# Three-slot buffers for adjacency and node features, a uniform software pipeline with a reordered stage list, and in-place residual and output updates in the two-layer GAT kernel

A Trainium2 kernel in raw Bass, reviewed for correctness before it was run.

## The reference

~~~python
import numpy as np
import jax
import jax.numpy as jnp
def _softmax(x, axis=-1):
    return jax.nn.softmax(x, axis=axis)
def _gelu(x):
    return jax.nn.gelu(x, approximate=True)
def _silu(x):
    return jax.nn.silu(x)
def _sigmoid(x):
    return jax.nn.sigmoid(x)
def _layernorm(x, axis=-1, eps=1e-05):
    m = jnp.mean(x, axis=axis, keepdims=True)
    v = jnp.var(x, axis=axis, keepdims=True)
    return (x - m) / jnp.sqrt(v + eps)
def _scatter_add(tgt, idx, src, axis=0):
    return tgt.at[idx].add(src)
def _segment_sum(src, seg, n):
    return jax.ops.segment_sum(src, seg, n)
kernel_name = 'mk_adj_preln_d2_adj_r2_321b0d'
def setup_inputs(seed: int=0):
    np.random.seed(seed)
    _w = jnp.asarray
    def _rec_inputs():
        import jax
        import jax.numpy as jnp
        _gk = jax.random.key(seed)
        x = -0.0002928 + 1 * jax.random.normal(jax.random.fold_in(_gk, 1), (8, 1024, 128), jnp.float32)
        _a = jax.random.bernoulli(jax.random.fold_in(_gk, 2), 0.015625, (8, 1024, 1024))
        adj = _a.astype(jnp.int32)
        return (x, adj)
    x, adj = _rec_inputs()
    def _L0_gnn_setup():
        import jax, jax.numpy as jnp
        import numpy as np
        IN_F = 128
        OUT_F = 128
        ALPHA = 0.2
        def _xavier(key, shape, gain=1.414):
            fan_in, fan_out = (shape[0], shape[1])
            limit = gain * np.sqrt(6.0 / (fan_in + fan_out))
            return jax.random.uniform(key, shape, jnp.float32, -limit, limit)
        key = jax.random.key(seed)
        k1, k2, k3, k4 = jax.random.split(key, 4)
        B, N = (8, 1024)
        h = jax.random.normal(k1, (B, N, IN_F), jnp.float32)
        adj = jax.random.randint(k2, (B, N, N), 0, 2, jnp.int32)
        W = _xavier(k3, (IN_F, OUT_F))
        a = _xavier(k4, (2 * OUT_F, 1))
        return {'h': h, 'adj': adj, 'W': W, 'a': a}
    _L0_gnn_all = _L0_gnn_setup()
    _L0_gnn_in = {k: v for k, v in _L0_gnn_all.items() if k in ('W', 'a')}
    del _L0_gnn_all
    def _L1_gnn_setup():
        import jax, jax.numpy as jnp
        import numpy as np
        NEG_INF = -1000000000.0
        LEAKY_SLOPE = 0.2
        key = jax.random.key(seed)
        k1, k2, k3, k4 = jax.random.split(key, 4)
        B, N, D_in, D_out = (8, 1024, 128, 128)
        x = jax.random.normal(k1, (B, N, D_in), dtype=jnp.float32)
        adj_matrix = jax.random.randint(k2, (B, N, N), 0, 2, dtype=jnp.int32)
        W = jax.random.normal(k3, (D_out, D_in), dtype=jnp.float32) / np.sqrt(D_in)
        a = jax.random.normal(k4, (1, 2 * D_out), dtype=jnp.float32) / np.sqrt(2 * D_out)
        return {'x': x, 'adj_matrix': adj_matrix, 'W': W, 'a': a}
    _L1_gnn_all = _L1_gnn_setup()
    _L1_gnn_in = {k: v for k, v in _L1_gnn_all.items() if k in ('W', 'a')}
    del _L1_gnn_all
    return {'x': x, 'adj': adj, 'L0_gnn_W': _L0_gnn_in['W'], 'L0_gnn_a': _L0_gnn_in['a'], 'L1_gnn_W': _L1_gnn_in['W'], 'L1_gnn_a': _L1_gnn_in['a']}
def reference(x, adj, L0_gnn_W, L0_gnn_a, L1_gnn_W, L1_gnn_a):
    import jax
    import jax.numpy as jnp
    def _L0_gnn_ref(h, adj, W, a):
        import jax, jax.numpy as jnp
        import numpy as np
        IN_F = 128
        OUT_F = 128
        ALPHA = 0.2
        def _xavier(key, shape, gain=1.414):
            fan_in, fan_out = (shape[0], shape[1])
            limit = gain * np.sqrt(6.0 / (fan_in + fan_out))
            return jax.random.uniform(key, shape, jnp.float32, -limit, limit)
        Wh = jnp.einsum('bni,io->bno', h, W)
        a1 = a[:OUT_F, 0]
        a2 = a[OUT_F:, 0]
        e1 = Wh @ a1
        e2 = Wh @ a2
        e = e1[:, :, None] + e2[:, None, :]
        e = jnp.where(e > 0, e, ALPHA * e)
        neg = jnp.float32(-9000000000000000.0)
        scores = jnp.where(adj > 0, e, neg)
        attention = jax.nn.softmax(scores, axis=2)
        h_prime = jnp.einsum('bnm,bmo->bno', attention, Wh)
        return jax.nn.elu(h_prime)
    def _L1_gnn_ref(x, adj_matrix, W, a):
        import jax, jax.numpy as jnp
        import numpy as np
        NEG_INF = -1000000000.0
        LEAKY_SLOPE = 0.2
        h = jnp.einsum('bnd,od->bno', x, W)
        D = h.shape[-1]
        a_left, a_right = (a[0, :D], a[0, D:])
        e = (h @ a_left)[:, :, None] + (h @ a_right)[:, None, :]
        e = jnp.where(e > 0, e, LEAKY_SLOPE * e)
        e = jnp.where(adj_matrix == 0, NEG_INF, e)
        alpha = jax.nn.softmax(e, axis=-1)
        return jnp.einsum('bij,bjd->bid', alpha, h)
    h = jnp.maximum(_layernorm(x, axis=-1), 0.0)
    x = x + _L0_gnn_ref(h, adj, L0_gnn_W, L0_gnn_a)
    h = jnp.maximum(_layernorm(x, axis=-1), 0.0)
    x = x + _L1_gnn_ref(h, adj, L1_gnn_W, L1_gnn_a)
    return x
_drawn_inputs = setup_inputs
def setup_inputs(seed=0):
    import zlib
    import numpy as np
    out = dict(_drawn_inputs(seed))
    spreads = {}
    factors = {}
    for name, (base, spread) in spreads.items():
        noise = np.random.default_rng([zlib.crc32(name.encode()), seed]).standard_normal(out[name].shape)
        drawn = base * np.exp(spread * noise) if base else spread * noise
        out[name] = jnp.asarray(drawn.astype(out[name].dtype))
    for name, factor in factors.items():
        out[name] = (out[name] * factor).astype(out[name].dtype)
    return out
~~~

## The kernel before

This version passed the check below.

~~~python
from contextlib import ExitStack
import concourse.bass as bass
from concourse import mybir
P = 128
F32 = mybir.dt.float32
I32 = mybir.dt.int32
ALU = mybir.AluOpType
ACT = mybir.ActivationFunctionType
AX_X = mybir.AxisListType.X
SLOPE = 0.2
EPS = 1e-5
EMPTY = 2.0 ** -112
Q_SCALE = 2.0 ** 80
def gat_two_layers(nc, x, adj, w0, w0t, a0, w1, w1t, a1, out):
    B, T, _, N = adj.shape
    D = x.shape[2]
    C = D + 1
    E = D + 2
    BANK = 512
    NB = 3
    LAST = 2 * B - 1
    TAKE_AFTER = 4
    bank_of = [(i // NB, i % NB) for i in range(T)]
    tiles_in = [NB, NB, T - 2 * NB]
    xv = x.rearrange("b (p t) d -> b p (t d)", t=T)
    ov = out.rearrange("b (p t) d -> b p (t d)", t=T)
    with ExitStack() as ctx:
        def sb(name, shape, dt=F32):
            return ctx.enter_context(nc.sbuf_tensor(name, shape, dt))
        def ps(name, shape):
            return ctx.enter_context(nc.psum_tensor(name, shape, F32))
        def sem(name):
            return ctx.enter_context(nc.semaphore(name))
        ident = sb("ident", [P, P])
        neg_half = sb("neg_half", [P, T])
        neg_one = sb("neg_one", [P, 1])
        gate = sb("gate", [P, 1])
        act_gate = sb("act_gate", [P, 1])
        w_ext = sb("w_ext", [P, 2, E])
        w_tr = sb("w_tr", [P, 2, D])
        a_cols = sb("a_cols", [P, 2, 2])
        adj_sb = sb("adj_sb", [P, 2 * T * N], I32)
        x0 = sb("x0", [P, 2 * T * D])
        x1 = sb("x1", [P, 2 * T * D])
        stats = sb("stats", [P, T, 6])
        mean2 = sb("mean2", [P, T])
        mdiff = sb("mdiff", [P, T])
        m2sum = sb("m2sum", [P, T])
        negmean = sb("negmean", [P, T])
        shift = sb("shift", [P, T])
        between = sb("between", [P, T])
        vareps = sb("vareps", [P, T])
        rstd = sb("rstd", [P, T])
        xn = sb("xn", [P, T, D])
        hT = sb("hT", [P, T * P])
        hsum = sb("hsum", [P, 1])
        wh = sb("wh", [P, 2, T, C])
        ecol = sb("ecol", [P, T, 2])
        emax = sb("emax", [P, 1])
        cmax = sb("cmax", [P, 1])
        zrow = sb("zrow", [P, T])
        args = sb("args", [P, 3, T])
        sqr = sb("sqr", [P, 2, 3, T])
        row_r = sb("row_r", [P, 2, N])
        uniform = sb("uniform", [P, 2, C])
        pbuf = sb("pbuf", [P, T, N])
        accs = sb("accs", [P, T, C])
        rec = sb("rec", [P, T])
        hp = sb("hp", [P, T, D])
        x0m = sb("x0m", [P, T * D])
        ex = sb("ex", [P, T * D])
        outb = sb("outb", [P, T * D])
        acc = ps("acc", [P, NB, BANK])
        prj = ps("prj", [P, NB, BANK])
        tp = ps("tp", [P, 2 * BANK])
        USUM = prj[:, NB - 1, tiles_in[-1] * E:tiles_in[-1] * E + D]
        w_in = sem("w_in")
        x_in = sem("x_in")
        x_second = sem("x_second")
        adj_in = [sem(f"adj_in{t}") for t in range(T)]
        const_set = sem("const_set")
        wa_done = sem("wa_done")
        wext_ready = sem("wext_ready")
        bn_done = sem("bn_done")
        halves_done = sem("halves_done")
        mean_ready = sem("mean_ready")
        vareps_ready = sem("vareps_ready")
        rstd_ready = sem("rstd_ready")
        shift_ready = sem("shift_ready")
        xn_ready = sem("xn_ready")
        tr_done = sem("tr_done")
        hT_ready = sem("hT_ready")
        prj_done = sem("prj_done")
        e_copied = sem("e_copied")
        wh_ready = sem("wh_ready")
        emax_ready = sem("emax_ready")
        emax_spread = sem("emax_spread")
        cmax_ready = sem("cmax_ready")
        z_ready = sem("z_ready")
        args_ready = sem("args_ready")
        sqr_ready = sem("sqr_ready")
        q_ready = sem("q_ready")
        r_spread = sem("r_spread")
        row_ready = sem("row_ready")
        p_ready = sem("p_ready")
        p_used = sem("p_used")
        acc_done = sem("acc_done")
        acc_copied = sem("acc_copied")
        rec_ready = sem("rec_ready")
        hp_ready = sem("hp_ready")
        x0m_ready = sem("x0m_ready")
        ex_ready = sem("ex_ready")
        elu_ready = sem("elu_ready")
        x1_ready = sem("x1_ready")
        out_ready = sem("out_ready")
        out_stored = sem("out_stored")
        def wait_x(eng, b):
            if isinstance(b, int) and b < 2:
                eng.wait_ge((x_in, x_second)[b], 16)
            else:
                eng.wait_ge(x_in, 16 * b)
        def x_at(buf, b):
            return buf[:, bass.ds((b % 2) * (T * D), T * D)]
        def x3_at(buf, b):
            return x_at(buf, b).rearrange("p (t d) -> p t d", t=T)
        def schedule(eng, stage, peel_in, peel_out):
            def pair(k):
                stage(2 * k + 1, 1, 0, k + 1, (1, k - 1), 1, None, [(2 * k + 3, 0, k + 2)])
                stage(2 * k + 2, 0, 1, k, (0, k + 1), 0, None, [(2 * k + 4, 1, k + 1)])
            peel_in()
            stage(0, 0, 0, 0, None, 0, None, None)
            stage(1, 1, 0, 1, (0, 0), 1, [(2, 1, 0)], [(3, 0, 2)])
            stage(2, 0, 1, 0, (0, 1), 0, None, [(4, 1, 1)], catch_up=True)
            pair(1)
            with eng.Fori(2, B - 2) as k:
                pair(k)
            stage(LAST - 2, 1, 0, B - 1, (1, B - 3), 1, None, None)
            stage(LAST - 1, 0, 1, B - 2, (0, B - 1), 1, [(LAST, 1, B - 1)], None)
            stage(LAST, 1, 1, B - 1, (1, B - 2), None, None, None)
            peel_out()
        block = ctx.enter_context(nc.Block())
        @block.sync
        def _(sp):
            def load_x(b):
                sp.dma_start(x_at(x0, b), xv[b]).then_inc(x_in, 16)
            def load_adj(b, t):
                sp.dma_start(adj_sb[:, bass.ds((b % 2) * (T * N) + t * N, N)],
                             adj[b, t]).then_inc(adj_in[t], 16)
            def store(b):
                sp.wait_ge(out_ready, b + 1)
                sp.dma_start(ov[b], outb[:, :]).then_inc(out_stored, 16)
            def later_loads(k):
                sp.wait_ge(x1_ready, k + 1)
                load_x(k + 2)
            def later_adj(k):
                for t in range(T):
                    sp.wait_ge(p_ready, 8 * (2 * k + 2) + t + 1)
                    load_adj(k + 2, t)
            load_x(0)
            sp.dma_start(x_at(x0, 1), xv[1]).then_inc(x_second, 16)
            for l, (w, wt, a) in enumerate(((w0, w0t, a0), (w1, w1t, a1))):
                sp.dma_start(w_tr[:, l, :], wt).then_inc(w_in, 16)
                sp.dma_start(a_cols[:, l, :], a).then_inc(w_in, 16)
                sp.dma_start(w_ext[:, l, 0:D], w).then_inc(w_in, 16)
            for t in range(T):
                load_adj(0, t)
            for t in range(T):
                sp.wait_ge(adj_in[t], 16)
                load_adj(1, t)
            later_loads(0)
            later_adj(0)
            with sp.Fori(1, B - 2) as k:
                later_loads(k)
                store(k - 1)
                later_adj(k)
            for b in range(B - 3, B):
                store(b)
            sp.wait_ge(out_stored, 16 * B)
        @block.gpsimd
        def _(pool):
            def normaliser(m):
                pool.wait_ge(vareps_ready, m + 1)
                if not isinstance(m, int) or m > 0:
                    pool.wait_ge(xn_ready, T * m)
                nc.gpsimd.tensor_tensor(rstd[:, :], vareps[:, :], neg_half[:, :],
                                        ALU.pow).then_inc(rstd_ready, 1)
                pool.wait_ge(rstd_ready, m + 1)
                nc.gpsimd.tensor_tensor(shift[:, :], negmean[:, :], rstd[:, :],
                                        ALU.mult).then_inc(shift_ready, 1)
            def epilogue(e, l, b):
                if l == 0:
                    if not isinstance(b, int) or b > 0:
                        pool.wait_ge(elu_ready, b)
                    wait_x(pool, b)
                    nc.gpsimd.tensor_tensor(x0m[:, :], x_at(x0, b),
                                            neg_one[:, 0:1].to_broadcast([P, T * D]),
                                            ALU.add).then_inc(x0m_ready, 1)
                pool.wait_ge(rec_ready, e + 1)
                if l == 1:
                    pool.wait_ge(x1_ready, b + 2 if not isinstance(b, int) else min(b + 2, B))
                    if isinstance(b, int) and b == B - 1:
                        pool.wait_ge(out_ready, b)
                elif isinstance(b, int) and b == 1:
                    pool.wait_ge(x1_ready, 1)
                elif not isinstance(b, int) or b > 1:
                    pool.wait_ge(out_ready, b - 1)
                nc.gpsimd.tensor_tensor(hp[:, :, :], accs[:, :, 0:D],
                                        rec[:, :].unsqueeze(2).to_broadcast([P, T, D]),
                                        ALU.mult).then_inc(hp_ready, 1)
                if l == 1:
                    if not isinstance(b, int) or b > 0:
                        pool.wait_ge(out_stored, 16 * b)
                    pool.wait_ge(hp_ready, e + 1)
                    nc.gpsimd.tensor_tensor(outb[:, :], hp[:, :, :].rearrange("p t d -> p (t d)"),
                                            x_at(x1, b),
                                            ALU.add).then_inc(out_ready, 1)
            def setup():
                nc.gpsimd.memset(ident[:, :], 0.0).then_inc(const_set, 1)
                pool.wait_ge(const_set, 1)
                nc.gpsimd.affine_select(out=ident[:, :], in_=ident[:, :],
                                        compare_op=ALU.not_equal, fill=1.0, base=0,
                                        pattern=[[-1, P]], channel_multiplier=1).then_inc(const_set, 1)
                nc.gpsimd.memset(neg_half[:, :], -0.5).then_inc(const_set, 1)
                nc.gpsimd.memset(neg_one[:, :], -1.0).then_inc(const_set, 1)
                nc.gpsimd.memset(uniform[:, :, D:C], EMPTY * N).then_inc(const_set, 1)
                pool.wait_ge(const_set, 5)
                normaliser(0)
                normaliser(1)
            def stage(n, g, l, b, epi, prep, norm_now, norm_next, catch_up=False):
                if epi is not None:
                    epilogue(n - 1, *epi)
                for item in (norm_now or []) + (norm_next or []):
                    normaliser(item[0])
            def last():
                epilogue(LAST, 1, B - 1)
            schedule(pool, stage, setup, last)
        @block.scalar
        def _(act):
            def normalise(m, l, b):
                if not isinstance(m, int) or m > 0:
                    act.wait_ge(tr_done, m)
                act.wait_ge(shift_ready, m + 1)
                nc.scalar.activation(act_gate[:, :], shift[:, 0:1], ACT.Copy)
                src = x3_at(x1 if l else x0, b)
                for t in range(T):
                    nc.scalar.activation(xn[:, t, :], src[:, t, :], ACT.Relu,
                                         bias=shift[:, t:t + 1],
                                         scale=rstd[:, t:t + 1]).then_inc(xn_ready, 1)
            def copy_hT(m):
                act.wait_ge(tr_done, m + 1)
                nc.scalar.activation(hT[:, :], tp[:, :], ACT.Copy,
                                     accum_out=hsum[:, :]).then_inc(hT_ready, 1)
            def exps(m, g):
                act.wait_ge(args_ready, m + 1)
                nc.scalar.activation(sqr[:, g, :, :], args[:, :, :], ACT.Exp).then_inc(sqr_ready, 1)
                act.wait_ge(sqr_ready, m + 1)
                nc.scalar.mul(wh[:, g, :, D], sqr[:, g, 1, :], Q_SCALE).then_inc(q_ready, 1)
            def scale_wh(m, g, tiles):
                act.wait_ge(q_ready, m + 1)
                for t in tiles:
                    k, s = bank_of[t]
                    nc.scalar.activation(wh[:, g, t, 0:D], prj[:, k, s * E:s * E + D], ACT.Copy,
                                         scale=wh[:, g, t, D:C]).then_inc(wh_ready, 1)
            def copy_row(m, g):
                act.wait_ge(r_spread, m + 1)
                nc.scalar.activation(row_r[:, g, :], tp[:, :], ACT.Copy).then_inc(row_ready, 1)
            def elu_exp(e, b):
                act.wait_ge(hp_ready, e + 1)
                if not isinstance(b, int) or b > 0:
                    act.wait_ge(elu_ready, b)
                nc.scalar.activation(ex[:, :], hp[:, :, :].rearrange("p t d -> p (t d)"),
                                     ACT.Exp).then_inc(ex_ready, 1)
            def rows(m, g):
                exps(m, g)
                scale_wh(m, g, range(4))
                copy_row(m, g)
                scale_wh(m, g, range(4, T))
            def setup():
                normalise(0, 0, 0)
                copy_hT(0)
                normalise(1, 0, 1)
                rows(0, 0)
                copy_hT(1)
            def stage(n, g, l, b, epi, prep, norm_now, norm_next, catch_up=False):
                if catch_up:
                    copy_hT(n + 1)
                if epi is not None and epi[0] == 0:
                    elu_exp(n - 1, epi[1])
                if norm_now:
                    normalise(*norm_now[0])
                    copy_hT(n + 1)
                if prep is not None:
                    rows(n + 1, 1 - g)
                if norm_next:
                    normalise(*norm_next[0])
                    if not norm_now:
                        copy_hT(n + 2)
            schedule(act, stage, setup, lambda: None)
        @block.vector
        def _(dve):
            def statistics(m, l, b):
                if l:
                    dve.wait_ge(x1_ready, b + 1)
                else:
                    wait_x(dve, b)
                nc.vector.memset(gate[:, :], 0.0)
                src = x3_at(x1 if l else x0, b)
                for t in range(T):
                    st = nc.vector.bn_stats(stats[:, t, :], src[:, t, :])
                st.then_inc(bn_done, 1)
            def moments(m):
                dve.wait_ge(bn_done, m + 1)
                if not isinstance(m, int) or m > 0:
                    dve.wait_ge(shift_ready, m)
                nc.vector.tensor_tensor(mdiff[:, :], stats[:, :, 1], stats[:, :, 4],
                                        ALU.subtract).then_inc(halves_done, 1)
                nc.vector.scalar_tensor_tensor(m2sum[:, :], stats[:, :, 2], D * EPS, stats[:, :, 5],
                                               ALU.add, ALU.add).then_inc(halves_done, 1)
                nc.vector.tensor_tensor(mean2[:, :], stats[:, :, 1], stats[:, :, 4],
                                        ALU.add).then_inc(halves_done, 1)
                dve.wait_ge(halves_done, 3 * m + 3)
                nc.vector.scalar_tensor_tensor(between[:, :], mdiff[:, :], 0.25, mdiff[:, :],
                                               ALU.mult, ALU.mult).then_inc(mean_ready, 1)
                nc.vector.tensor_scalar(negmean[:, :], mean2[:, :], -0.5, None,
                                        ALU.mult).then_inc(mean_ready, 1)
                dve.wait_ge(mean_ready, 2 * m + 2)
                nc.vector.scalar_tensor_tensor(vareps[:, :], m2sum[:, :], 1.0 / D, between[:, :],
                                               ALU.mult, ALU.add).then_inc(vareps_ready, 1)
            def copy_e(m, g):
                dve.wait_ge(prj_done, m + 1)
                full = prj[:, 0:2, 0:NB * E].rearrange("p b (s e) -> p b s e", e=E)[:, :, :, D:E]
                nc.vector.tensor_copy(ecol[:, 0:2 * NB, :].rearrange("p (b s) e -> p b s e", b=2),
                                      full).then_inc(e_copied, 1)
                part = prj[:, 2, 0:tiles_in[2] * E].rearrange("p (s e) -> p s e", e=E)[:, :, D:E]
                nc.vector.tensor_copy(ecol[:, 2 * NB:T, :], part).then_inc(e_copied, 1)
                nc.vector.tensor_scalar(uniform[:, g, 0:D], USUM, EMPTY, None,
                                        ALU.mult).then_inc(e_copied, 1)
                dve.wait_ge(e_copied, 3 * m + 3)
                nc.vector.tensor_reduce(emax[:, :], ecol[:, :, 1], AX_X, ALU.max).then_inc(emax_ready, 1)
            def exp_args(m):
                dve.wait_ge(emax_spread, m + 1)
                nc.vector.tensor_reduce(cmax[:, :], tp[:, 0:P], AX_X, ALU.max).then_inc(cmax_ready, 1)
                dve.wait_ge(cmax_ready, m + 1)
                nc.vector.tensor_scalar(zrow[:, :], ecol[:, :, 0], cmax[:, 0:1], 0.0, ALU.add,
                                        ALU.max).then_inc(z_ready, 1)
                nc.vector.tensor_scalar(args[:, 0, :], ecol[:, :, 1], cmax[:, 0:1], 1.0 - SLOPE,
                                        ALU.subtract, ALU.mult)
                nc.vector.tensor_scalar(args[:, 1, :], ecol[:, :, 1], cmax[:, 0:1], SLOPE,
                                        ALU.subtract, ALU.mult)
                dve.wait_ge(z_ready, m + 1)
                nc.vector.tensor_scalar(args[:, 2, :], zrow[:, :], SLOPE - 1.0, None,
                                        ALU.mult).then_inc(args_ready, 1)
            def mask(n, g, l, b, t):
                if l == 0:
                    dve.wait_ge(adj_in[t], 16 * (b + 1))
                if (not isinstance(n, int) or n > 0) and t in (0, 3):
                    dve.wait_ge(p_used, T * (n - 1) + (3 if t == 0 else TAKE_AFTER + 1))
                if t == 0:
                    dve.wait_ge(row_ready, n + 1)
                nc.vector.scalar_tensor_tensor(
                    pbuf[:, t, :], row_r[:, g, :], sqr[:, g, 0, t:t + 1],
                    adj_sb[:, bass.ds((b % 2) * (T * N) + t * N, N)],
                    ALU.max, ALU.min).then_inc(p_ready, 1)
            def copy_acc(e, g, k):
                if k == 0 and not (isinstance(e, int) and e == 0):
                    dve.wait_ge(hp_ready, e)
                if k < 2:
                    dve.wait_ge(acc_done, 2 * e + k + 1)
                else:
                    dve.wait_ge(p_used, 8 * e + 8)
                w = tiles_in[k]
                nc.vector.tensor_tensor(
                    accs[:, k * NB:k * NB + w, :],
                    acc[:, k, 0:w * C].rearrange("p (s c) -> p s c", c=C),
                    uniform[:, g, :].unsqueeze(1).to_broadcast([P, w, C]),
                    ALU.add).then_inc(acc_copied, 1)
            def take_acc(e, g):
                for k in range(NB):
                    copy_acc(e, g, k)
                dve.wait_ge(acc_copied, NB * e + NB)
                nc.vector.reciprocal(rec[:, :], accs[:, :, D]).then_inc(rec_ready, 1)
            def elu_half(b):
                dve.wait_ge(ex_ready, b + 1)
                dve.wait_ge(x0m_ready, b + 1)
                nc.vector.scalar_tensor_tensor(ex[:, :], ex[:, :], 1.0, x0m[:, :], ALU.min,
                                               ALU.add).then_inc(elu_ready, 1)
            def elu_rest(b):
                dve.wait_ge(elu_ready, b + 1)
                if not isinstance(b, int) or b > 1:
                    dve.wait_ge(out_ready, b - 1)
                nc.vector.scalar_tensor_tensor(
                    x_at(x1, b), hp[:, :, :].rearrange("p t d -> p (t d)"), 0.0, ex[:, :],
                    ALU.max, ALU.add).then_inc(x1_ready, 1)
            def elu_residual(b):
                elu_half(b)
                elu_rest(b)
            def setup():
                statistics(0, 0, 0)
                moments(0)
                dve.wait_ge(wa_done, 1)
                nc.vector.tensor_copy(w_ext[:, :, D:E],
                                      prj[:, 0, 0:4].rearrange("p (l e) -> p l e", l=2)
                                      ).then_inc(wext_ready, 1)
                statistics(1, 0, 1)
                moments(1)
                copy_e(0, 0)
                exp_args(0)
            def stage(n, g, l, b, epi, prep, norm_now, norm_next, catch_up=False):
                def elu():
                    if epi is not None and epi[0] == 0:
                        elu_residual(epi[1])
                def norms(items):
                    for item in items or []:
                        statistics(*item)
                        moments(item[0])
                def masks(*tiles):
                    for t in tiles:
                        mask(n, g, l, b, t)
                masks(*range(TAKE_AFTER + 1))
                if epi is not None:
                    take_acc(n - 1, 1 - g)
                masks(5)
                if norm_now:
                    elu()
                    norms(norm_now)
                    masks(6, 7)
                    copy_e(n + 1, 1 - g)
                    exp_args(n + 1)
                    norms(norm_next)
                elif catch_up:
                    masks(6)
                    elu()
                    copy_e(n + 1, 1 - g)
                    masks(7)
                    exp_args(n + 1)
                    norms(norm_next)
                else:
                    if prep is not None:
                        copy_e(n + 1, 1 - g)
                    masks(6)
                    if prep is not None:
                        exp_args(n + 1)
                    elu()
                    norms(norm_next)
                    masks(7)
            schedule(dve, stage, setup, lambda: take_acc(LAST, 1))
        @block.tensor
        def _(pe):
            def transposes(m):
                pe.wait_ge(xn_ready, T * m + T)
                if not isinstance(m, int) or m > 0:
                    pe.wait_ge(row_ready, m)
                for t in range(T):
                    mm = nc.tensor.transpose(tp[:, t * P:(t + 1) * P], xn[:, t, :], ident[:, :])
                mm.then_inc(tr_done, 1)
            def project(m, l):
                pe.wait_ge(hT_ready, m + 1)
                if not isinstance(m, int) or m > 0:
                    pe.wait_ge(wh_ready, T * m)
                for t, (k, s) in enumerate(bank_of):
                    nc.tensor.matmul(prj[:, k, s * E:(s + 1) * E], hT[:, t * P:(t + 1) * P],
                                     w_ext[:, l, :], start=(s == 0), stop=True,
                                     skip_group_check=True)
                nc.tensor.matmul(USUM, hsum[:, 0:1].to_broadcast([P, P]), w_ext[:, l, 0:D],
                                 start=False, stop=True, skip_group_check=True).then_inc(prj_done, 1)
            def spread_emax(m):
                pe.wait_ge(emax_ready, m + 1)
                nc.tensor.transpose(tp[:, 0:P], emax[:, 0:1].to_broadcast([P, P]),
                                    ident[:, :]).then_inc(emax_spread, 1)
            def spread_r(m, g):
                pe.wait_ge(sqr_ready, m + 1)
                for t in range(T):
                    mm = nc.tensor.transpose(tp[:, t * P:(t + 1) * P],
                                             sqr[:, g, 2, t:t + 1].to_broadcast([P, P]), ident[:, :])
                mm.then_inc(r_spread, 1)
            def attend(n, g, t):
                if t % 4 == 0:
                    pe.wait_ge(wh_ready, T * n + t + 4)
                pe.wait_ge(p_ready, T * n + t + 1)
                for i, (k, s) in enumerate(bank_of):
                    if t == 0 and s == 0 and not (isinstance(n, int) and n == 0):
                        pe.wait_ge(acc_copied, NB * (n - 1) + k + 1)
                    mm = nc.tensor.matmul(acc[:, k, s * C:(s + 1) * C],
                                          pbuf[:, t, i * P:(i + 1) * P], wh[:, g, t, :],
                                          start=(t == 0 and s == 0), stop=(t == T - 1),
                                          skip_group_check=True)
                    if t == T - 1 and s == NB - 1:
                        mm.then_inc(acc_done, 1)
                mm.then_inc(p_used, 1)
            def setup():
                pe.wait_ge(w_in, 96)
                pe.wait_ge(const_set, 5)
                for l in range(2):
                    mm = nc.tensor.matmul(prj[:, 0, 2 * l:2 * l + 2], w_tr[:, l, :], a_cols[:, l, :],
                                          start=(l == 0), stop=True, skip_group_check=True)
                mm.then_inc(wa_done, 1)
                transposes(0)
                pe.wait_ge(wext_ready, 1)
                project(0, 0)
                spread_emax(0)
                spread_r(0, 0)
                transposes(1)
            def stage(n, g, l, b, epi, prep, norm_now, norm_next, catch_up=False):
                def tiles(*ts):
                    for t in ts:
                        attend(n, g, t)
                if norm_now:
                    tiles(0, 1, 2, 3, 4, 5, 6)
                    transposes(n + 1)
                    tiles(7)
                    project(n + 1, prep)
                    spread_emax(n + 1)
                    spread_r(n + 1, 1 - g)
                elif catch_up:
                    tiles(0)
                    transposes(n + 1)
                    tiles(1)
                    project(n + 1, prep)
                    tiles(2)
                    spread_emax(n + 1)
                    tiles(3)
                    spread_r(n + 1, 1 - g)
                    tiles(4, 5, 6)
                    transposes(n + 2)
                    tiles(7)
                else:
                    if prep is not None:
                        project(n + 1, prep)
                    tiles(0)
                    if prep is not None:
                        spread_emax(n + 1)
                    tiles(1)
                    if prep is not None:
                        spread_r(n + 1, 1 - g)
                    tiles(2, 3, 4, 5, 6)
                    if norm_next:
                        transposes(n + 2)
                    tiles(7)
            schedule(pe, stage, setup, lambda: None)
def kernel(x, adj, L0_gnn_W, L0_gnn_a, L1_gnn_W, L1_gnn_a):
    import numpy as np
    import concourse.bacc as bacc
    from concourse.bass_utils import run_bass_kernel_spmd
    x = np.ascontiguousarray(x)
    b, n, d = x.shape
    t = n // P
    adj = np.asarray(adj).reshape(b, P, t, P, t).transpose(0, 4, 3, 2, 1).reshape(b, t, P, n)
    w0, w1 = np.asarray(L0_gnn_W), np.asarray(L1_gnn_W)
    ins = {
        "x": x, "adj": adj,
        "w0": w0, "w0t": w0.T, "a0": np.asarray(L0_gnn_a).reshape(2, d).T,
        "w1": w1.T, "w1t": w1, "a1": np.asarray(L1_gnn_a).reshape(2, d).T,
    }
    nc = bacc.Bacc("TRN2", target_bir_lowering=False, num_devices=1)
    arrays, aps = {}, []
    for name, a in ins.items():
        a = np.ascontiguousarray(a)
        arrays[f"in_{name}"] = a
        aps.append(nc.dram_tensor(f"in_{name}", a.shape, mybir.dt.from_np(a.dtype),
                                  kind="ExternalInput").ap())
    res = nc.dram_tensor("out_x", x.shape, F32, kind="ExternalOutput").ap()
    gat_two_layers(nc, *aps, res)
    r = run_bass_kernel_spmd(nc, [arrays], core_ids=[0])
    return r.results[0]["out_x"]
~~~

## The change

The rewrite deepens the adjacency, `x0` and `x1` rings from two slots to three. The first three layer-0 stages then run back to back, and each layer-1 stage up to batch 4 is interleaved with a layer-0 stage three batches ahead. Every stage can then prepare stage n+1 and normalise stage n+2 in one fixed order, which removes the special `norm_now` and `catch_up` branches. The buffers `x0m` and `outb` disappear: GpSimd subtracts one from `x0` in place and adds the layer-1 result into `x1` in place, and the store reads `x1` directly.

~~~diff
--- before.py
+++ after.py
@@ -18,8 +18,9 @@
     E = D + 2
     BANK = 512
     NB = 3
     LAST = 2 * B - 1
+    SLOTS = 3
     TAKE_AFTER = 4
     bank_of = [(i // NB, i % NB) for i in range(T)]
     tiles_in = [NB, NB, T - 2 * NB]
     xv = x.rearrange("b (p t) d -> b p (t d)", t=T)
@@ -38,11 +39,11 @@
         act_gate = sb("act_gate", [P, 1])
         w_ext = sb("w_ext", [P, 2, E])
         w_tr = sb("w_tr", [P, 2, D])
         a_cols = sb("a_cols", [P, 2, 2])
-        adj_sb = sb("adj_sb", [P, 2 * T * N], I32)
-        x0 = sb("x0", [P, 2 * T * D])
-        x1 = sb("x1", [P, 2 * T * D])
+        adj_sb = sb("adj_sb", [P, SLOTS * T * N], I32)
+        x0 = sb("x0", [P, SLOTS * T * D])
+        x1 = sb("x1", [P, SLOTS * T * D])
         stats = sb("stats", [P, T, 6])
         mean2 = sb("mean2", [P, T])
         mdiff = sb("mdiff", [P, T])
         m2sum = sb("m2sum", [P, T])
@@ -66,18 +67,16 @@
         pbuf = sb("pbuf", [P, T, N])
         accs = sb("accs", [P, T, C])
         rec = sb("rec", [P, T])
         hp = sb("hp", [P, T, D])
-        x0m = sb("x0m", [P, T * D])
         ex = sb("ex", [P, T * D])
-        outb = sb("outb", [P, T * D])
         acc = ps("acc", [P, NB, BANK])
         prj = ps("prj", [P, NB, BANK])
         tp = ps("tp", [P, 2 * BANK])
         USUM = prj[:, NB - 1, tiles_in[-1] * E:tiles_in[-1] * E + D]
         w_in = sem("w_in")
+        x_first = [sem(f"x_first{b}") for b in range(SLOTS)]
         x_in = sem("x_in")
-        x_second = sem("x_second")
         adj_in = [sem(f"adj_in{t}") for t in range(T)]
         const_set = sem("const_set")
         wa_done = sem("wa_done")
         wext_ready = sem("wext_ready")
@@ -114,67 +113,75 @@
         x1_ready = sem("x1_ready")
         out_ready = sem("out_ready")
         out_stored = sem("out_stored")
         def wait_x(eng, b):
-            if isinstance(b, int) and b < 2:
-                eng.wait_ge((x_in, x_second)[b], 16)
+            if isinstance(b, int) and b < SLOTS:
+                eng.wait_ge(x_first[b], 16)
             else:
-                eng.wait_ge(x_in, 16 * b)
+                eng.wait_ge(x_in, 16 * (b - SLOTS + 1))
         def x_at(buf, b):
-            return buf[:, bass.ds((b % 2) * (T * D), T * D)]
+            return buf[:, bass.ds((b % SLOTS) * (T * D), T * D)]
         def x3_at(buf, b):
             return x_at(buf, b).rearrange("p (t d) -> p t d", t=T)
-        def schedule(eng, stage, peel_in, peel_out):
-            def pair(k):
-                stage(2 * k + 1, 1, 0, k + 1, (1, k - 1), 1, None, [(2 * k + 3, 0, k + 2)])
-                stage(2 * k + 2, 0, 1, k, (0, k + 1), 0, None, [(2 * k + 4, 1, k + 1)])
-            peel_in()
-            stage(0, 0, 0, 0, None, 0, None, None)
-            stage(1, 1, 0, 1, (0, 0), 1, [(2, 1, 0)], [(3, 0, 2)])
-            stage(2, 0, 1, 0, (0, 1), 0, None, [(4, 1, 1)], catch_up=True)
-            pair(1)
-            with eng.Fori(2, B - 2) as k:
-                pair(k)
-            stage(LAST - 2, 1, 0, B - 1, (1, B - 3), 1, None, None)
-            stage(LAST - 1, 0, 1, B - 2, (0, B - 1), 1, [(LAST, 1, B - 1)], None)
-            stage(LAST, 1, 1, B - 1, (1, B - 2), None, None, None)
-            peel_out()
+        def adj_at(b, t):
+            return adj_sb[:, bass.ds((b % SLOTS) * (T * N) + t * N, N)]
+        def schedule(eng, stage, setup, last):
+            def pair(b):
+                stage(2 * b + 3, 1, 1, b, (0, b + 2), 0, (1, b + 1))
+                stage(2 * b + 4, 0, 0, b + 3, (1, b), 1, (0, b + 4))
+            setup()
+            stage(0, 0, 0, 0, None, 0, (0, 2))
+            stage(1, 1, 0, 1, (0, 0), 0, (1, 0))
+            stage(2, 0, 0, 2, (0, 1), 1, (0, 3))
+            pair(0)
+            with eng.Fori(1, B - 4) as b:
+                pair(b)
+            stage(LAST - 4, 1, 1, B - 4, (0, B - 2), 0, (1, B - 3))
+            stage(LAST - 3, 0, 0, B - 1, (1, B - 4), 1, (1, B - 2))
+            stage(LAST - 2, 1, 1, B - 3, (0, B - 1), 1, (1, B - 1))
+            stage(LAST - 1, 0, 1, B - 2, (1, B - 3), 1, None)
+            stage(LAST, 1, 1, B - 1, (1, B - 2), None, None)
+            last()
         block = ctx.enter_context(nc.Block())
         @block.sync
         def _(sp):
-            def load_x(b):
+            def load_adj(b, t):
+                sp.dma_start(adj_at(b, t), adj[b, t]).then_inc(adj_in[t], 16)
+            def later_x(b):
+                sp.wait_ge(x1_ready, b - SLOTS + 1)
+                if not isinstance(b, int) or b > SLOTS:
+                    sp.wait_ge(x_in, 16 * (b - SLOTS))
                 sp.dma_start(x_at(x0, b), xv[b]).then_inc(x_in, 16)
-            def load_adj(b, t):
-                sp.dma_start(adj_sb[:, bass.ds((b % 2) * (T * N) + t * N, N)],
-                             adj[b, t]).then_inc(adj_in[t], 16)
+            def later_adj(b):
+                for t in range(T):
+                    sp.wait_ge(p_ready, T * (2 * b + 3) + t + 1)
+                    load_adj(b + SLOTS, t)
             def store(b):
                 sp.wait_ge(out_ready, b + 1)
-                sp.dma_start(ov[b], outb[:, :]).then_inc(out_stored, 16)
-            def later_loads(k):
-                sp.wait_ge(x1_ready, k + 1)
-                load_x(k + 2)
-            def later_adj(k):
-                for t in range(T):
-                    sp.wait_ge(p_ready, 8 * (2 * k + 2) + t + 1)
-                    load_adj(k + 2, t)
-            load_x(0)
-            sp.dma_start(x_at(x0, 1), xv[1]).then_inc(x_second, 16)
+                sp.dma_start(ov[b], x_at(x1, b)).then_inc(out_stored, 16)
+            for b in range(2):
+                sp.dma_start(x_at(x0, b), xv[b]).then_inc(x_first[b], 16)
             for l, (w, wt, a) in enumerate(((w0, w0t, a0), (w1, w1t, a1))):
                 sp.dma_start(w_tr[:, l, :], wt).then_inc(w_in, 16)
                 sp.dma_start(a_cols[:, l, :], a).then_inc(w_in, 16)
                 sp.dma_start(w_ext[:, l, 0:D], w).then_inc(w_in, 16)
             for t in range(T):
                 load_adj(0, t)
-            for t in range(T):
-                sp.wait_ge(adj_in[t], 16)
-                load_adj(1, t)
-            later_loads(0)
-            later_adj(0)
-            with sp.Fori(1, B - 2) as k:
-                later_loads(k)
-                store(k - 1)
-                later_adj(k)
-            for b in range(B - 3, B):
+            sp.dma_start(x_at(x0, 2), xv[2]).then_inc(x_first[2], 16)
+            for b in range(1, SLOTS):
+                for t in range(T):
+                    sp.wait_ge(adj_in[t], 16 * b)
+                    load_adj(b, t)
+            later_x(3)
+            later_x(4)
+            with sp.Fori(0, B - 5) as b:
+                later_adj(b)
+                later_x(b + 5)
+                store(b)
+            for b in range(B - 5, B - SLOTS):
+                later_adj(b)
+                store(b)
+            for b in range(B - SLOTS, B):
                 store(b)
             sp.wait_ge(out_stored, 16 * B)
         @block.gpsimd
         def _(pool):
@@ -188,33 +195,29 @@
                 nc.gpsimd.tensor_tensor(shift[:, :], negmean[:, :], rstd[:, :],
                                         ALU.mult).then_inc(shift_ready, 1)
             def epilogue(e, l, b):
                 if l == 0:
-                    if not isinstance(b, int) or b > 0:
-                        pool.wait_ge(elu_ready, b)
                     wait_x(pool, b)
-                    nc.gpsimd.tensor_tensor(x0m[:, :], x_at(x0, b),
+                    nc.gpsimd.tensor_tensor(x_at(x0, b), x_at(x0, b),
                                             neg_one[:, 0:1].to_broadcast([P, T * D]),
                                             ALU.add).then_inc(x0m_ready, 1)
+                if l == 1 and not (isinstance(b, int) and b > B - SLOTS):
+                    pool.wait_ge(x1_ready, b + SLOTS)
+                elif l == 1:
+                    pool.wait_ge(out_ready, b)
+                elif not isinstance(b, int) or b >= SLOTS:
+                    pool.wait_ge(out_ready, b - 2)
+                elif b > 0:
+                    pool.wait_ge(x1_ready, b)
                 pool.wait_ge(rec_ready, e + 1)
-                if l == 1:
-                    pool.wait_ge(x1_ready, b + 2 if not isinstance(b, int) else min(b + 2, B))
-                    if isinstance(b, int) and b == B - 1:
-                        pool.wait_ge(out_ready, b)
-                elif isinstance(b, int) and b == 1:
-                    pool.wait_ge(x1_ready, 1)
-                elif not isinstance(b, int) or b > 1:
-                    pool.wait_ge(out_ready, b - 1)
                 nc.gpsimd.tensor_tensor(hp[:, :, :], accs[:, :, 0:D],
                                         rec[:, :].unsqueeze(2).to_broadcast([P, T, D]),
                                         ALU.mult).then_inc(hp_ready, 1)
                 if l == 1:
-                    if not isinstance(b, int) or b > 0:
-                        pool.wait_ge(out_stored, 16 * b)
                     pool.wait_ge(hp_ready, e + 1)
-                    nc.gpsimd.tensor_tensor(outb[:, :], hp[:, :, :].rearrange("p t d -> p (t d)"),
-                                            x_at(x1, b),
-                                            ALU.add).then_inc(out_ready, 1)
+                    nc.gpsimd.tensor_tensor(x_at(x1, b),
+                                            hp[:, :, :].rearrange("p t d -> p (t d)"),
+                                            x_at(x1, b), ALU.add).then_inc(out_ready, 1)
             def setup():
                 nc.gpsimd.memset(ident[:, :], 0.0).then_inc(const_set, 1)
                 pool.wait_ge(const_set, 1)
                 nc.gpsimd.affine_select(out=ident[:, :], in_=ident[:, :],
@@ -225,13 +228,13 @@
                 nc.gpsimd.memset(uniform[:, :, D:C], EMPTY * N).then_inc(const_set, 1)
                 pool.wait_ge(const_set, 5)
                 normaliser(0)
                 normaliser(1)
-            def stage(n, g, l, b, epi, prep, norm_now, norm_next, catch_up=False):
+            def stage(n, g, l, b, epi, prep, norm):
                 if epi is not None:
                     epilogue(n - 1, *epi)
-                for item in (norm_now or []) + (norm_next or []):
-                    normaliser(item[0])
+                if norm is not None:
+                    normaliser(n + 2)
             def last():
                 epilogue(LAST, 1, B - 1)
             schedule(pool, stage, setup, last)
         @block.scalar
@@ -280,22 +283,16 @@
                 copy_hT(0)
                 normalise(1, 0, 1)
                 rows(0, 0)
                 copy_hT(1)
-            def stage(n, g, l, b, epi, prep, norm_now, norm_next, catch_up=False):
-                if catch_up:
-                    copy_hT(n + 1)
+            def stage(n, g, l, b, epi, prep, norm):
                 if epi is not None and epi[0] == 0:
                     elu_exp(n - 1, epi[1])
-                if norm_now:
-                    normalise(*norm_now[0])
-                    copy_hT(n + 1)
                 if prep is not None:
                     rows(n + 1, 1 - g)
-                if norm_next:
-                    normalise(*norm_next[0])
-                    if not norm_now:
-                        copy_hT(n + 2)
+                if norm is not None:
+                    normalise(n + 2, *norm)
+                    copy_hT(n + 2)
             schedule(act, stage, setup, lambda: None)
         @block.vector
         def _(dve):
             def statistics(m, l, b):
@@ -358,9 +355,9 @@
                 if t == 0:
                     dve.wait_ge(row_ready, n + 1)
                 nc.vector.scalar_tensor_tensor(
                     pbuf[:, t, :], row_r[:, g, :], sqr[:, g, 0, t:t + 1],
-                    adj_sb[:, bass.ds((b % 2) * (T * N) + t * N, N)],
+                    adj_at(b, t),
                     ALU.max, ALU.min).then_inc(p_ready, 1)
             def copy_acc(e, g, k):
                 if k == 0 and not (isinstance(e, int) and e == 0):
                     dve.wait_ge(hp_ready, e)
@@ -381,14 +378,14 @@
                 nc.vector.reciprocal(rec[:, :], accs[:, :, D]).then_inc(rec_ready, 1)
             def elu_half(b):
                 dve.wait_ge(ex_ready, b + 1)
                 dve.wait_ge(x0m_ready, b + 1)
-                nc.vector.scalar_tensor_tensor(ex[:, :], ex[:, :], 1.0, x0m[:, :], ALU.min,
+                nc.vector.scalar_tensor_tensor(ex[:, :], ex[:, :], 1.0, x_at(x0, b), ALU.min,
                                                ALU.add).then_inc(elu_ready, 1)
             def elu_rest(b):
                 dve.wait_ge(elu_ready, b + 1)
-                if not isinstance(b, int) or b > 1:
-                    dve.wait_ge(out_ready, b - 1)
+                if not isinstance(b, int) or b >= SLOTS:
+                    dve.wait_ge(out_stored, 16 * (b - SLOTS + 1))
                 nc.vector.scalar_tensor_tensor(
                     x_at(x1, b), hp[:, :, :].rearrange("p t d -> p (t d)"), 0.0, ex[:, :],
                     ALU.max, ALU.add).then_inc(x1_ready, 1)
             def elu_residual(b):
@@ -404,46 +401,27 @@
                 statistics(1, 0, 1)
                 moments(1)
                 copy_e(0, 0)
                 exp_args(0)
-            def stage(n, g, l, b, epi, prep, norm_now, norm_next, catch_up=False):
-                def elu():
-                    if epi is not None and epi[0] == 0:
-                        elu_residual(epi[1])
-                def norms(items):
-                    for item in items or []:
-                        statistics(*item)
-                        moments(item[0])
+            def stage(n, g, l, b, epi, prep, norm):
                 def masks(*tiles):
                     for t in tiles:
                         mask(n, g, l, b, t)
                 masks(*range(TAKE_AFTER + 1))
                 if epi is not None:
                     take_acc(n - 1, 1 - g)
                 masks(5)
-                if norm_now:
-                    elu()
-                    norms(norm_now)
-                    masks(6, 7)
+                if prep is not None:
                     copy_e(n + 1, 1 - g)
+                masks(6)
+                if prep is not None:
                     exp_args(n + 1)
-                    norms(norm_next)
-                elif catch_up:
-                    masks(6)
-                    elu()
-                    copy_e(n + 1, 1 - g)
-                    masks(7)
-                    exp_args(n + 1)
-                    norms(norm_next)
-                else:
-                    if prep is not None:
-                        copy_e(n + 1, 1 - g)
-                    masks(6)
-                    if prep is not None:
-                        exp_args(n + 1)
-                    elu()
-                    norms(norm_next)
-                    masks(7)
+                if epi is not None and epi[0] == 0:
+                    elu_residual(epi[1])
+                if norm is not None:
+                    statistics(n + 2, *norm)
+                    moments(n + 2)
+                masks(7)
             schedule(dve, stage, setup, lambda: take_acc(LAST, 1))
         @block.tensor
         def _(pe):
             def transposes(m):
@@ -499,44 +477,22 @@
                 project(0, 0)
                 spread_emax(0)
                 spread_r(0, 0)
                 transposes(1)
-            def stage(n, g, l, b, epi, prep, norm_now, norm_next, catch_up=False):
-                def tiles(*ts):
-                    for t in ts:
-                        attend(n, g, t)
-                if norm_now:
-                    tiles(0, 1, 2, 3, 4, 5, 6)
-                    transposes(n + 1)
-                    tiles(7)
+            def stage(n, g, l, b, epi, prep, norm):
+                if prep is not None:
                     project(n + 1, prep)
+                attend(n, g, 0)
+                if prep is not None:
                     spread_emax(n + 1)
+                attend(n, g, 1)
+                if prep is not None:
                     spread_r(n + 1, 1 - g)
-                elif catch_up:
-                    tiles(0)
-                    transposes(n + 1)
-                    tiles(1)
-                    project(n + 1, prep)
-                    tiles(2)
-                    spread_emax(n + 1)
-                    tiles(3)
-                    spread_r(n + 1, 1 - g)
-                    tiles(4, 5, 6)
+                for t in range(2, T - 1):
+                    attend(n, g, t)
+                if norm is not None:
                     transposes(n + 2)
-                    tiles(7)
-                else:
-                    if prep is not None:
-                        project(n + 1, prep)
-                    tiles(0)
-                    if prep is not None:
-                        spread_emax(n + 1)
-                    tiles(1)
-                    if prep is not None:
-                        spread_r(n + 1, 1 - g)
-                    tiles(2, 3, 4, 5, 6)
-                    if norm_next:
-                        transposes(n + 2)
-                    tiles(7)
+                attend(n, g, T - 1)
             schedule(pe, stage, setup, lambda: None)
 def kernel(x, adj, L0_gnn_W, L0_gnn_a, L1_gnn_W, L1_gnn_a):
     import numpy as np
     import concourse.bacc as bacc
~~~

## The check

The check is the build for the chip, then a run in the instruction-level simulator with its race detector on. The run must end, and the outputs must be finite and agree with the reference within bounds. The ways it can end:

A. it passes
B. a data race: two accesses to the same memory (SBUF, PSUM or DRAM) that nothing orders, a PSUM bank conflict among them
C. a semaphore race: a wait that different increments can meet, or an increment or clear that is not ordered with a wait and can change what the wait sees
D. deadlock or hang: instructions wait on each other for ever, whether the build finds the cycle, the simulator stops, or the run times out
E. NaN or inf turns up in an output or on the way
F. wrong values: finite, but they differ from the reference by more than the check allows
G. a read of memory that was never written or still holds another tile's data, or an access out of bounds
H. the build refuses the kernel: no space, an operand or instruction that the hardware rules do not allow, or a check of the builder such as low-precision accumulation
I. the chip stops the program with an error

## The review, before the run

**Schedule.** Stages 0 to 2 are (0,0), (0,1), (0,2). `pair(b)` gives n=2b+3 as (1,b) and n=2b+4 as (0,b+3). `pair(0)` plus `Fori(1, B - 4)` covers n=3 to 10, and the tail covers 11 to 15. Every `epi` names stage n-1, every `prep` the layer of n+1, and every `norm` stage n+2. At stage 13 `norm` needs x1(7), which `elu_residual(7)` writes earlier in the same DVE stage.

**In-place `x0` (least margin).** GpSimd writes `x_at(x0, b)` before its `rec_ready` wait, while ACT `normalise` also reads that slot. Pool program order closes this. The epilogue of stage e runs in Pool stage e+1. In Pool stage e-1 (in setup for e=0), `normaliser(e+1)` already passed `pool.wait_ge(xn_ready, T * m)`, so normalise(e) is finished. The statistics read is closed by `vareps_ready`. DVE reads the slot after `x0m_ready` b+1. The reload waits `x1_ready, b - SLOTS + 1`, which follows `elu_half` of the old tenant.

**In-place `x1`.** Pool's add comes after `rec_ready`, which follows ACT's normalise through `wh_ready`, PE and DVE. The store waits `out_ready` b+1. The next writer, `elu_rest(b)`, waits `out_stored, 16 * (b - SLOTS + 1)`, which is store(b-3), the slot's previous tenant.

**`out_stored` ambiguity.** `elu_rest(b)` sits in stage 2b-1 for b≥3. store(b-2) needs Pool's epilogue in stage 2b, after DVE `take_acc` there, so it cannot be counted early. At b=7 the wait is 80 and only stores 0 to 4 can have been issued. Stores 5 to 7 may overlap, but the only wait left is the full 128.

**`x_in` and `adj_in`.** The first three x loads have their own semaphores. `later_x` waits `x_in` for the preceding load, so one is in flight at a time: b=5 waits 32 after loads 3 and 4. Adjacency load b+3 waits `p_ready` 8(2b+3)+t+1, the last read of adj(b) by stage (1,b). By then load b+2 has been consumed, so one load per semaphore is outstanding.

**`hp` and `ex`.** Before epilogue (1,b) with b≤5 the previous `hp` user is (0,b+2), and the wait is `x1_ready` b+3. For b=6 and 7 it is (1,b-1), with `out_ready` b. For layer 0 with b≥3 it is (1,b-3), with `out_ready` b-2. For b=1 and 2 it is `x1_ready` b. These waits also order ACT's next `ex` write behind the earlier `elu_rest`.

**Deadlock.** SP runs `later_adj(b)` (stage 2b+3), `later_x(b+5)` (x1(b+2), stage 2b+3), then `store(b)` (stage 2b+4). adj(b+3) is issued before stage 2b+4 needs it. store(0) comes before `elu_rest(3)` in stage 5, and store(4) from stage 12 comes before `elu_rest(7)` in stage 13. Initial stages 0 to 2 now use the old steady order. In stage 0, transposes(2) waits `xn_ready` 24 and `row_ready` 2, both met by ACT stage 0 without mask 7.

**PSUM.** `tp` goes emax, r, then transposes, guarded by `hT_ready`, `sqr_ready` and `row_ready`. `prj` is guarded by `wh_ready` and `acc` by `acc_copied`. All eight banks are used, as before.

**Space.** The tensors sum to about 197,150 bytes per partition, of which 98,304 is adjacency. That is slightly above 192 KiB but below the roughly 208 KiB that the Trainium skill's SBUF page gives for trn2.

**Indices.** (b%3) offsets end at 24,576 for adjacency and 3,072 for x, exactly the allocations. SP reaches x(7) and adj(7) and no further. The remaining builder question is whether `%` by three on a loop value lowers as `% 2` did.

**Numerics.** The arithmetic is unchanged: min(exp,1)+(x-1)+max(hp,0), then the plain add.

The place that deserves the least trust is the early in-place write of `x0`, with the modulo lowering second.

A 0.86, B 0.04, C 0.02, D 0.02, E 0.005, F 0.01, G 0.01, H 0.03, I 0.005

Forecast: A.

## The result

The version passed the check.

## Why

The risky parts are the slots that are written again and the rebased counts. Each holds by a line that can be checked with numbers. The check passed as a whole, and no version with a wait left out was run.

**`x1` slots.** Slot b%3 is read last by the store of batch b-3, since `outb` is gone and SP now sends `x_at(x1, b)` itself. `elu_rest` closes this with `dve.wait_ge(out_stored, 16 * (b - SLOTS + 1))`. `out_ready` shows only that GpSimd's add is done, so this wait alone orders the DMA read before the write.

One store lower in that count, or a wait on `out_ready`, would leave a data race (not run). The count cannot be met early. For b≥3, `elu_rest(b)` sits in DVE stage 2b-1, and store b-2 needs a `take_acc` from DVE stage 2b.

**`x_in` base.** The first three loads use `x_first`, so only five loads raise `x_in`, to 80 in total. `eng.wait_ge(x_in, 16 * (b - SLOTS + 1))` asks for exactly 80 at b=7. The old `16 * b` would have asked for 112 and never been met (not run). `later_x` also waits for the load before, so two loads never share the count.

**`x0` in place.** GpSimd subtracts one before it waits on `rec_ready`, so the ACT read of that slot must already be finished. `pool.wait_ge(xn_ready, T * m)` in an earlier Pool stage guarantees it. Before the epilogue of a layer-0 stage e, Pool has run `normaliser(e+1)` and, in stage e, `normaliser(e+2)`.

The reload follows `sp.wait_ge(x1_ready, b - SLOTS + 1)`. That increment comes from `elu_rest` of the old tenant, which DVE runs after the `elu_half` that reads `x0`.

**`adj_sb` slots.** Load b+3 waits for `T * (2 * b + 3) + t + 1` on `p_ready`. This is the mask of tile t in stage (1,b), the last reader.

**`hp` and `ex`.** For layer 1 up to b=5 the hp write waits for `x1_ready` b+3, so `elu_rest(b+2)` has read hp. For layer 0 with b≥3 it waits for `out_ready` b-2. That add itself came after `x1_ready` b, so ACT's next write of `ex` follows `elu_rest(b-1)`.

**Order inside a stage.** In DVE stage 1 the statistics of (1,0) need x1(0), and in stage 13 those of (1,7) need x1(7). Both are written by `elu_residual` in the same stage. The code places `elu_residual(epi[1])` ahead of `statistics(n + 2, *norm)`. Swapped, DVE would wait for its own later increment, a deadlock (not run).

**Carried over.** Apart from the dropped branches, the engine order within a stage is that of the old `else` branch. The earlier version passed with it, so the PSUM guards keep their meaning.

**Space.** The tensors sum to 197,152 bytes per partition. That is below the roughly 208 KiB which the review cites for trn2.

**Not settled.** The pass does not show which waits have slack. It shows that `%` by three on a loop value builds here, not that it does in every form. No timing is shown.

## On a chip

The pass does not show how the DMA stores and loads, whose engines finish independently by the Trainium skill's DMA page, behave in real timing; the code waits for full multiples of 16 before it reads loaded data or rewrites a stored `x1` slot. ScalarE's table error for `ACT.Exp`, which the Trainium skill's ScalarE page measures at up to 165 ULP, was not compared on a chip here. No chip run is shown.

## The review in hindsight

The forecast was right. The step that decided it was counting `out_stored` against the stage numbers: `elu_rest(b)` in stage 2b-1 cannot be satisfied by store(b-2). Beside it, the `hp` table per batch range and the rebased `x_in` counts closed further reuse questions.

One flaw is in the ranking. The review calls the in-place `x0` write the place with the "least margin" and quotes only `normaliser(e+1)`. Pool also runs `normaliser(e+2)` in stage e before that write, which waits for even more of `xn_ready`, so the place is ordered twice. The thinner place is the `out_stored` wait, the only line between the store's read of `x1` and the next write.

The review also names stage 13 as the case where statistics need an `x1` written earlier in the same stage. Stage 1 with batch 0 is the same case and was not listed.

## What to carry to other kernels

When a staging buffer is removed and a DMA reads the working buffer directly, the next writer of that slot must be ordered after the DMA's read, here by a wait on the DMA's completion count, because the signal that the data is ready does not show that the read has ended. When the first loads move to semaphores of their own, recount the shared semaphore's total and check that the last wait equals it. When a ring grows deeper, list for each batch which stage used the slot or scratch buffer last, including the peeled first and last stages, and match each wait to that stage.
